# A change to a kernel

A Trainium2 kernel in Tile. Each change is traced through the code before it is run; then its result is given, and at the end why.

## The inputs

From the reference program:

~~~python
kernel_name = 'mk_macaron_d4_jaxref_r8_8adc66'
~~~

The reference program's inputs, by name, type and shape:

~~~text
L0_attn_x: float32 [4, 512, 128]
L0_attn_w_qkv: float32 [384, 128]
L0_attn_w_out: float32 [128, 128]
L0_attn_rel_emb: float32 [129, 8]
L0_ffn_input_patterns: float32 [1024, 128]
L0_ffn_process_input_weights: float32 [512, 1024]
L0_ffn_process_values: float32 [512, 64]
L0_ffn_output_input_weights: float32 [1024, 64]
L0_ffn_output_patterns: float32 [1024, 128]
L1_attn_Wq: float32 [128, 128]
L1_attn_Wk: float32 [128, 128]
L1_attn_Wv: float32 [128, 128]
L1_attn_Wo: float32 [128, 128]
L1_attn_Wb: float32 [128, 16]
L1_attn_bb: float32 [16]
L1_ffn_in_proj_w: float32 [384, 128]
L1_ffn_in_proj_b: float32 [384]
L1_ffn_out_proj_w: float32 [128, 128]
L1_ffn_out_proj_b: float32 [128]
L1_ffn_gate_w: float32 [8, 128]
L1_ffn_gate_b: float32 [8]
L1_ffn_expert_w: float32 [8, 128, 128]
L1_ffn_expert_b: float32 [8, 128]
L1_ffn_ln1_w: float32 [128]
L1_ffn_ln1_b: float32 [128]
L1_ffn_ln2_w: float32 [128]
L1_ffn_ln2_b: float32 [128]
L2_attn_Wqkv: float32 [384, 128]
L2_attn_Wout: float32 [128, 128]
L2_ffn_router_w: float32 [128, 8]
L2_ffn_router_b: float32 [8]
L2_ffn_w1: float32 [8, 128, 1024]
L2_ffn_b1: float32 [8, 1024]
L2_ffn_w2: float32 [8, 512, 128]
L2_ffn_b2: float32 [8, 128]
L3_attn_Wq: float32 [128, 128]
L3_attn_bq: float32 [128]
L3_attn_Wk: float32 [128, 128]
L3_attn_bk: float32 [128]
L3_attn_Wv: float32 [128, 128]
L3_attn_bv: float32 [128]
L3_attn_Wo: float32 [128, 128]
L3_attn_bo: float32 [128]
L3_ffn_wqkv: float32 [2, 128, 1536]
L3_ffn_q_scale: float32 [2, 64]
L3_ffn_k_scale: float32 [2, 64]
L3_ffn_wo: float32 [2, 512, 128]
L3_ffn_ln_g: float32 [2, 128]
L3_ffn_ln_b: float32 [2, 128]
L3_ffn_w1: float32 [2, 128, 682]
L3_ffn_b1: float32 [2, 682]
L3_ffn_w2: float32 [2, 341, 128]
L3_ffn_b2: float32 [2, 128]
~~~

## The kernel

This version passes the check below. Parts that the changes do not touch are left out, as marked.

~~~python
import math
from collections import deque
from contextlib import contextmanager
import numpy as np
import concourse.bass as bass
import concourse.tile as tile
from concourse import mybir
from concourse._compat import with_exitstack
from concourse.bass import ts
from concourse.masks import make_identity
F32, I32 = mybir.dt.float32, mybir.dt.int32
AF = mybir.ActivationFunctionType
ALU = mybir.AluOpType
AX = mybir.AxisListType
P = 128
B, S, D, H, HD = 4, 512, 128, 16, 8
NT = B * S // P
TB = S // P
NEG = -1.0e30
BIG = 3.0e38
GONE = -3.0e38
SC8 = 1.0 / math.sqrt(HD)
HID = int(D * 4 * 2 / 3)
HCH = [(0, 128), (128, 128), (256, HID - 256)]
KI, KP, KO = 128, 64, 128
SLOTS = NT + 7
class Columns:
    def __init__(self, blocks):
        self.at, self.n = {}, 0
        for name, width in blocks:
            self.at[name] = (self.n, self.n + width)
            self.n += width
    def __call__(self, t, name):
        a, b = self.at[name]
        return t[:, a:b]
    def pack(self, parts):
        out = np.zeros((P, self.n), np.float32)
        for name, (a, b) in self.at.items():
            v = np.asarray(parts[name])
            v = v.reshape(v.shape[0], -1)
# ... lines 41 to 47 stand in the diff
W0 = Columns([
    ("ip", 1024), ("piw", 8 * 512), ("pv", 4 * 64), ("oiw", 1024), ("op", 8 * 128),
    ("wqkv", 384), ("wo", 128), ("E", 512),
])
WS = Columns([
    ("1a_w", 400), ("1a_wo", 128),
    ("1f_wq", 128), ("1f_wk", 128), ("1f_wv", 128), ("1f_wo", 128), ("1f_bq", 1), ("1f_bk", 1),
    ("gate", 8), ("ew", 1024), ("eb", 128),
    ("2a_q", 128), ("2a_qs", 128), ("2a_k", 128), ("2a_ks", 128), ("2a_v", 128), ("2a_o", 128),
    ("2f_rw", 8),
])
WS3 = Columns([
    ("3a_q", 128), ("3a_qs", 128), ("3a_k", 128), ("3a_ks", 128), ("3a_v", 128), ("3a_o", 128),
    ("3a_bq", 1), ("3a_bqs", 1), ("3a_bk", 1), ("3a_bks", 1),
])
W2F = Columns([("w1", 1024), ("w2", 4 * 128), ("b1", 8), ("b2", 128)])
W3 = Columns([
    (f"{n}{l}", w)
    for l in range(2)
    for n, w in (
        ("wq", 512), ("wk", 512), ("wv", 512), ("wo", 512), ("w1", 2 * HID), ("w2", 384), ("tab", TB * 256),
# ... lines 69 to 78 left out
def tile_macaron(ctx, tc, x_in, const_in, vec_in, w0_in, ws_in, ws3_in, w2f_in, w3_in, out):
# ... lines 80 to 82 left out
    dram = ctx.enter_context(pool("dram", space=bass.MemoryType.DRAM))
    psum = {}
    @contextmanager
    def banks(name, **bufs):
        with pool(name, space=bass.MemoryType.PSUM) as p:
            psum["pool"], psum["bufs"] = p, bufs or {"s": 4, "t": 2, "m": 2}
            yield
    def bank(tag, name):
        n = 2 if tag in "kqd" else 1
        return psum["pool"].tile([P, n * 512], F32, tag=tag, name=name, bufs=psum["bufs"][tag])
    x = keep.tile([P, NT, D], F32, name="x")
# ... lines 94 to 97 left out
    for a, b in ((W0.at["ip"][0], W0.at["ip"][1]), (W0.at["piw"][0], W0.at["op"][1]), (W0.at["wqkv"][0], W0.n)):
# ... lines 99 to 109 left out
    def const(name):
        return CONST(cst, name)
    CT, ST, causal, kmask, kmax = const("CT"), const("ST"), const("causal"), const("kmask"), const("kmax")
    y = keep.tile([P, NT, D], F32, name="y")
    yT = keep.tile([P, B, S], F32, name="yT")
    yTf = yT.rearrange("p b s -> p (b s)")
    last_evac = [0]
    def evac(dst, src):
        last_evac[0] ^= 1
        if last_evac[0]:
            nc.scalar.copy(dst, src)
        else:
            nc.vector.tensor_copy(dst, src)
    def mm(dst, lhsT, rhs, start=True, stop=True):
        nc.tensor.matmul(dst, lhsT=lhsT, rhs=rhs, start=start, stop=stop)
    def transpose(dst, src):
        return nc.tensor.transpose(dst, src, ident[: src.shape[0], : src.shape[0]])
    def mm_in_order(dst, lhsT, rhs, start=True, stop=True):
        tc.keep_in_program_order(nc.tensor.matmul(dst, lhsT=lhsT, rhs=rhs, start=start, stop=stop))
    def transpose_in_order(dst, src):
        tc.keep_in_program_order(transpose(dst, src))
    def bcast(ap, n):
        return ap[:, :, None].to_broadcast([ap.shape[0], ap.shape[1], n])
    def rows(ap, n):
        return ap[:, None, :].to_broadcast([ap.shape[0], n, ap.shape[1]])
    def inverse_root(sb, dst, src, name, op, c, eng=None):
        n = src.shape[-1]
# ... lines 137 to 139 left out
        eng.tensor_scalar(xx, src, c, None, op)
        eng.tensor_scalar(yy.bitcast(I32), xx.bitcast(I32), -0.5, float(0x5F3759DF), ALU.mult, ALU.add)
        for i in range(3):
            to = dst if i == 2 else yy
            eng.tensor_mul(t, yy, yy)
            if eng is nc.vector:
                eng.scalar_tensor_tensor(t, t, -0.5, xx, ALU.mult, ALU.mult)
                eng.scalar_tensor_tensor(to, t, 1.5, yy, ALU.add, ALU.mult)
# ... lines 148 to 171 left out
    def statistics(src, b, eng=None):
        st = keep.tile([P, TB, 6], F32, tag="ln_st", name="ln_st", bufs=2)
        mv = keep.tile([P, TB, 2], F32, tag="ln_mv", name="ln_mv", bufs=3)
        r = keep.tile([P, TB], F32, tag="ln_r", name="ln_r", bufs=3)
        for t in range(TB):
            nc.vector.bn_stats(st[:, t, :], src[:, b * TB + t, :])
            nc.vector.bn_aggr(mv[:, t, :], st[:, t, :])
        inverse_root(keep, r, mv[:, :, 1], "ir4", ALU.add, 1e-5, eng or nc.gpsimd)
        return mv, r
    def scaled(dst, src, b, stats):
        mv, r = stats
        for t in range(b * TB, b * TB + TB):
            i = t - b * TB
            nc.vector.tensor_scalar(dst[:, t, :], src[:, t, :], mv[:, i, 0:1], r[:, i : i + 1], ALU.subtract, ALU.mult)
    def normalize(dst, src, b, eng=None):
        scaled(dst, src, b, statistics(src, b, eng))
    def turn(b):
        pt = bank("m", "pt_y")
        for t in range(TB):
            transpose_in_order(pt[:, ts(t, P)], y[:, b * TB + t, :])
        nc.scalar.copy(yT[:, b, :], pt)
    clock, chains = [0], []
    def chain(b):
        parts = deque()
        chains.append([b, clock[0], parts])
        return lambda gap, f, products=True: parts.append((gap, f, products))
# ... lines 198 to 202 left out
    def tick(busy=False):
        clock[0] += 1
        for c in list(chains):
            while c[2] and clock[0] >= c[1] + c[2][0][0] and not (busy and c[2][0][2]):
                busy |= c[2][0][2]
                run(c)
    def leave_normed(b, spare, gap, eng=None):
        st = []
        spare(1, lambda: st.append(statistics(x, b, eng)), False)
        def scale():
            scaled(y, x, b, st[0])
            ready.add(b)
        spare(gap, scale, False)
        spare(gap, lambda: turn(b))
# ... lines 217 to 221 left out
    def take(b):
        finish_chains(b)
        if b in ready:
            ready.discard(b)
            return True
        return False
# ... lines 228 to 231 left out
    def begin(sb):
        finish_chains()
        if ready:
            for b in range(B):
                begin_sequence(b)
        else:
            layernorm(sb, y, x)
            to_yT()
    def project_out(sb, o, rec, wo):
        ao = sb.tile([P, D], F32, tag="ao", name="ao", bufs=2)
        if rec is None:
            nc.vector.tensor_copy(ao, o)
        else:
            nc.vector.tensor_mul(
                ao.rearrange("p (h d) -> p h d", d=HD), o.rearrange("p (h d) -> p h d", d=HD), bcast(rec, HD)
            )
        pt = bank("t", "pt_o")
        transpose(pt[:, :D], ao)
        aoT = sb.tile([P, P], F32, tag="aoT", name="aoT", bufs=2)
        nc.scalar.copy(aoT, pt[:, :D])
        po = bank("m", "po")
        mm(po[:, :D], aoT, wo)
        return po[:, :D]
    def softmax_heads(sb, s, n):
        m = s.shape[1]
        mx = sb.tile([P, m], F32, tag="sm_mx", name="sm_mx")
        nc.vector.tensor_reduce(mx, s, AX.X, ALU.max)
        nc.vector.tensor_sub(s, s, bcast(mx, n))
        nc.scalar.activation(s, s, AF.Exp, scale=SC8)
        sm = sb.tile([P, m], F32, tag="sm_sm", name="sm_sm", bufs=2)
        nc.vector.tensor_reduce(sm, s, AX.X, ALU.add)
        nc.vector.reciprocal(sm, sm)
        return sm
    def softmax8(sb, lg):
        r = sb.tile([P, lg.shape[1]], F32, tag="s8", name="s8")
        nc.vector.tensor_reduce(r, lg, AX.X, ALU.max)
        nc.vector.tensor_sub(lg, lg, bcast(r, 8))
        nc.scalar.activation(lg, lg, AF.Exp)
        nc.vector.tensor_reduce(r, lg, AX.X, ALU.add)
        nc.vector.reciprocal(r, r)
        nc.vector.tensor_mul(lg, lg, bcast(r, 8))
    def first_max(sb, g, name):
# ... lines 274 to 276 left out
        nc.vector.tensor_reduce(m, g, AX.X, ALU.max)
        nc.vector.tensor_tensor(oh, g, bcast(m, 8), ALU.is_equal)
        nc.vector.tensor_mul(oh, oh, rows(const("rev"), n))
        nc.vector.tensor_reduce(m, oh, AX.X, ALU.max)
        nc.vector.tensor_tensor(oh, oh, bcast(m, 8), ALU.is_equal)
        return oh
    def l0_ffn(tag):
        with pool(tag) as sb:
            begin(sb)
            acc = sb.tile([P, 8, B], F32, name="acc")
            ip = W0(w0, "ip")
            for c in range(8):
                for b in range(B):
                    pa = bank("s", "pa")
                    mm(pa, ip[:, ts(c, P)], yT[:, b, :])
# ... lines 292 to 314 left out
            for half in range(2):
                pt = bank("t", "pt_a")
                for c in range(4):
                    transpose(pt[:B, ts(c, P)], acc[:, half * 4 + c, :])
                nc.vector.tensor_scalar_mul(ra[:, ts(half, 512)], pt[:B, :], 1.0 / S)
            w, _ = top(ra, 1024, KI, "in")
# ... lines 321 to 323 left out
            for c in range(8):
                mm(pp[:B, :], reprT[:, c, :], piw[:, c, :], c == 0, c == 7)
# ... lines 326 to 331 left out
            nc.scalar.activation(ea, pa, AF.Exp, bias=nm)
            sm = sb.tile([B, 1], F32, name="sm")
            pw = masked(w, ea, 512, "pw", accum_out=sm)
            nc.vector.reciprocal(sm, sm)
            nc.vector.tensor_scalar_mul(pw, pw, sm)
            pwT = columns(pw, 4, "pwT")
            pg = bank("m", "pg")
            pv = W0(w0, "pv").rearrange("p (c n) -> p c n", n=64)
            for c in range(4):
                mm(pg[:64, :B], pv[:, c, :], pwT[:, c, :], c == 0, c == 3)
            agg = sb.tile([64, B], F32, name="agg")
            nc.vector.tensor_copy(agg, pg[:64, :B])
            oa = sb.tile([B, 1024], F32, tag="ra", name="oa")
            oiw = W0(w0, "oiw")
            for half in range(2):
                po = bank("m", "po0")
                mm(po[:B, :], agg, oiw[:64, ts(half, 512)])
                nc.scalar.activation(oa[:, ts(half, 512)], po[:B, :], AF.Gelu)
            w, _ = top(oa, 1024, KO, "out")
            oT = columns(masked(w, oa, 1024, "osel"), 8, "oT")
            po = bank("m", "po1")
            op = W0(w0, "op").rearrange("p (c n) -> p c n", n=D)
            for c in range(8):
                mm(po[:B, :D], oT[:, c, :], op[:, c, :], c == 0, c == 7)
            o4 = sb.tile([B, D], F32, name="o4")
            nc.vector.tensor_copy(o4, po[:B, :D])
            pb = bank("m", "pb")
            selb = const("selb")
            for b in range(B):
                mm(pb[:, ts(b, D)], selb[:B, ts(b, P)], o4)
            for b in range(B):
# ... lines 363 to 459 stand in the diff
            mj = kmask[:, j : j + 1]
            if j % 2:
                nc.scalar.activation(km[:, j, :], src, AF.Identity, scale=mj)
            else:
                nc.vector.tensor_scalar_mul(km[:, j, :], src, mj)
        return km
    LEAD = 5
    VW = HD + 1
    MIX = dict(k=1, q=2, o=1, m=1)
    def marked_keys(sb, src, bias):
        km = sb.tile([P, 4, S], F32, tag="km", name="km", bufs=2)
        for j in range(4):
            mj, bj = kmask[:, j : j + 1], bias[:, j : j + 1]
            if j % 2:
                nc.scalar.activation(km[:, j, :], src, AF.Identity, scale=mj, bias=bj)
            else:
                nc.vector.tensor_scalar(km[:, j, :], src, mj, bj, ALU.mult, ALU.add)
        return km
    def attention_tiles(sb):
        vh, nm = [], []
        for i in range(2):
            v = sb.tile([P, TB, H * VW + 32 - VW], F32, tag=f"vh{i}", name=f"vh{i}")
            nc.gpsimd.memset(v, 1.0)
            vh.append(v)
            n = sb.tile([P, TB, P], F32, tag=f"nm{i}", name=f"nm{i}")
            nc.gpsimd.memset(n, 0.0)
            nm.append(n)
        return vh, nm
    def values(vh, b, wv, bias):
        pv = bank("m", "pv")
        for t in range(TB):
            mm_in_order(pv[:, ts(t, D)], yT[:, b, ts(t, P)], wv)
        b3 = bass.AP(bias.tensor, bias.offset, [list(bias.ap[0]), [0, TB], [HD, H], [1, HD]])
        nc.vector.tensor_add(
            vh[:, :, : H * VW].rearrange("p t (h c) -> p t h c", c=VW)[:, :, :, :HD],
            pv.rearrange("p (t h d) -> p t h d", h=H, d=HD), b3,
        )
    def dense_attention(sb, prepare, finish, wo, masked):
# ... lines 498 to 502 left out
        def seq(b):
            if b not in seqs:
                seqs[b] = {"vh": vhs[b % 2], "ao": sb.tile([P, TB, D], F32, tag="ao", name="ao", bufs=2)}
            return seqs[b]
        def maxima(step, half):
            (b, j), qt = units[step // TB], order[step % TB]
            qT, km = seqs[b]["q"], seqs[b]["k"]
            nk = (qt + 1) * P if masked else S
            pq = bank("q", "pq_at")
            for i in range(2):
                g = half * 2 + i
                mm_in_order(
                    pq[:, i * 512 : i * 512 + nk],
                    qT[32 * g : 32 * g + 32, ts(qt, P)], km[32 * g : 32 * g + 32, j, :nk],
                )
            nm = nms[j % 2]
            if not masked:
                a = nm[:, qt, 0:1]
                to = bass.AP(a.tensor, a.offset + 64 * half + HD * (j ^ 1), [list(a.ap[0]), [32, 2]])
                nc.vector.tensor_reduce(to, pq.rearrange("p (i n) -> p i n", i=2), AX.X, ALU.max)
                return
            for i in range(2):
                at = 64 * half + 32 * i + HD * (j ^ 1)
                s = sb.tile([P, S], F32, tag="s", name="s")
                nc.vector.tensor_tensor_reduce(
                    s[:, :nk], pq[:, i * 512 : i * 512 + nk], causal[:, S - nk :], 1.0, -BIG, ALU.add, ALU.max,
                    nm[:, qt, at : at + 1],
                )
        def queries(u):
            b, j = units[u]
            pm = bank("m", "pm_at")
            for qt in range(TB):
                transpose_in_order(pm[:, ts(qt, P)], nms[j % 2][:, qt, :])
            qx = sb.tile([P, S], F32, tag="qx", name="qx", bufs=2)
            nc.vector.tensor_add(qx, pm, seqs[b]["q"])
            qxs[u] = qx
        def scores(step, half):
            u, kt = step // TB, step % TB
            b, j = units[u]
            q0 = kt * P if masked else 0
            pk = bank("k", "pk_at").rearrange("p (i n) -> p i n", i=2)
            for i in range(2):
                g = half * 2 + i
                mm_in_order(
                    pk[:, i, q0:], seqs[b]["k"][32 * g : 32 * g + 32, j, ts(kt, P)], qxs[u][32 * g : 32 * g + 32, q0:]
                )
            return pk
        def weights(step, half, pk):
            q0 = step % TB * P if masked else 0
            PT = sb.tile([P, 2, S], F32, tag="PT", name="PT", bufs=4)
            nc.scalar.activation(PT[:, :, q0:], pk[:, :, q0:], AF.Exp, scale=SC8)
            if masked:
                d = PT[:, :, q0 : q0 + P]
# ... lines 556 to 558 left out
            PTs[step, half] = PT
        def with_values(step, half):
            u, kt = step // TB, step % TB
            b, j = units[u]
            q0 = kt * P if masked else 0
            if kt == 0 and half == 0:
                pos[u] = bank("o", "po_at")
            PT = PTs.pop((step, half))
            for i in range(2):
                g = half * 2 + i
                at = (4 * g + j) * VW
                mm_in_order(
                    pos[u][32 * g : 32 * g + 32, q0:], seqs[b]["vh"][:, kt, at : at + 32], PT[:, i, q0:],
                    kt == 0, kt == TB - 1,
                )
        def end(u):
            b, j = units[u]
            ao, oT = seqs[b]["ao"], oTs.pop(u)
# ... lines 577 to 580 left out
            rec = sb.tile([P, 16], F32, tag="rec", name="rec", bufs=2)
# ... lines 582 to 585 left out
        def output(b):
            pt = bank("m", "pt_ao")
            for t in range(TB):
                transpose_in_order(pt[:, ts(t, P)], seqs[b]["ao"][:, t, :])
            aoT = sb.tile([P, S], F32, tag="oT", name="aoT")
            nc.scalar.copy(aoT, pt)
            seqs[b]["aoT"] = aoT
        def project(b):
            po = bank("m", "po_ao")
# ... lines 595 to 612 left out
        for n in range(-LEAD, n_steps + 5):
            for half in range(2):
                pk = scores(n, half) if 0 <= n < n_steps else None
# ... lines 616 to 630 left out
    def l1_ffn(tag, xb):
        with pool(tag) as sb, banks(tag + "ps", **MIX):
# ... lines 633 to 635 left out
            def prepare(b, vh, seq):
# ... lines 637 to 640 left out
                def scale():
                    if not seq["ready"]:
                        scaled(y, x, b, seq.pop("stats"))
                def features():
                    if not seq["ready"]:
                        turn(b)
                def rotate():
# ... lines 648 to 650 left out
                    t2 = sb.tile([P, S], F32, tag="s", name="t2")
# ... lines 652 to 654 left out
                def queries():
                    pq = bank("m", "pq1")
                    mm_in_order(pq, WS(ws, "1f_wq"), seq["in"])
                    seq["q"] = sb.tile([P, S], F32, tag="qT", name="qT", bufs=2)
                    nc.scalar.activation(seq["q"], pq, AF.Identity, bias=bq)
                def keys():
                    pk = bank("m", "pk1")
                    mm_in_order(pk, WS(ws, "1f_wk"), seq["in"])
                    kT = sb.tile([P, S], F32, tag="kT", name="kT")
                    nc.scalar.copy(kT, pk)
                    seq["k"] = marked_keys(sb, kT, bkm)
# ... lines 666 to 675 left out
    def l1_experts(sb, b):
        yb, xb = y[:, ts(b, TB), :], x[:, ts(b, TB), :]
# ... lines 678 to 741 left out
    def l1_attn():
        with pool("l1a") as sb, banks("l1aps", d=2, m=3, o=1):
            w, wo = WS(ws, "1a_w"), WS(ws, "1a_wo")
            vms = []
            for i in range(2):
                vms.append(sb.tile([P, TB, 4, D], F32, name=f"vm{i}"))
# ... lines 748 to 764 left out
            def scale(b):
                qkv, vm = seqs[b]["qkv"], vms[b % 2]
                rn = sb.tile([P, TB * 32], F32, tag="rn", name="rn")
                nc.vector.tensor_reduce(rn, seqs[b].pop("sq").rearrange("p t (h d) -> p (t h) d", d=HD), AX.X, ALU.add)
                inverse_root(sb, rn, rn, "ir128", ALU.max, 1e-24)
                beta = sb.tile([P, TB, H], F32, tag="beta", name="beta")
                nc.vector.tensor_add(beta, qkv[:, :, 384:400], rows(VEC(vec, "1a_bb"), TB))
                nc.scalar.activation(beta, beta, AF.Sigmoid)
                qk = qkv[:, :, 0:256].rearrange("p t (h d) -> p t h d", d=HD)
                r4 = rn.rearrange("p (t h) -> p t h", t=TB)[:, :, :, None].to_broadcast([P, TB, 32, HD])
                nc.vector.tensor_mul(qk, qk, r4)
                for t in range(TB):
                    a = vm[:, t, 0, 0:1]
                    to = bass.AP(a.tensor, a.offset, [list(a.ap[0]), [32, 4], [D + HD, 4], [1, HD]])
                    nc.vector.tensor_mul(
                        to, qkv[:, t, 256:384].rearrange("p (g j d) -> p g j d", g=4, j=4),
                        beta[:, t, :].rearrange("p (g j) -> p g j", g=4)[:, :, :, None].to_broadcast([P, 4, 4, HD]),
                    )
# ... lines 783 to 795 left out
                PT = sb.tile([P, H, P], F32, tag="PT", name="PT", bufs=2)
# ... lines 797 to 838 left out
            def output(n):
                b, t = n // TB, n % TB
                pz = bank("m", "pz_1a")
                mm_in_order(pz[:, :D], steps.pop(n)["oT"], wo)
                xt = x[:, b * TB + t, :]
                nc.vector.tensor_add(xt, pz[:, :D], xt)
                if t == TB - 1:
                    leave_normed(b, chain(b), 4)
                    del seqs[b]
# ... lines 848 to 873 left out
            before = sb.tile([P, NT, 8], F32, name="before")
# ... lines 875 to 895 left out
            to = sb.tile([P, NT, 8], F32, name="to")
# ... lines 897 to 962 left out
    def l2_attn():
        with pool("l2a") as sb:
            begin(sb)
            for b in range(B):
# ... lines 967 to 972 left out
                    t2 = sb.tile([P, S], F32, tag="t2", name="t2")
# ... lines 974 to 1006 left out
                rec = softmax_heads(sb, s.rearrange("p t (h k) -> p (t h) k", k=32), 32)
                for t in range(TB):
# ... lines 1009 to 1011 left out
                    PT = sb.tile([P, 4, P], F32, tag="PT", name="PT", bufs=2)
                    evac(PT.rearrange("p a b -> p (a b)"), pt)
                    po = bank("m", "po_2a")
# ... lines 1015 to 1017 left out
                    pr = project_out(sb, po[:, :D], rec[:, ts(t, H)], WS(ws, "2a_o"))
                    xt = x[:, b * TB + t, :]
                    nc.vector.tensor_add(xt, pr, xt)
    def l3_attn():
        with pool("l3a") as sb:
            with banks("l3apa", **MIX):
                def prepare(b, vh, seq):
# ... lines 1025 to 1029 left out
                    def second(n):
                        p2 = bank("m", "p2")
                        mm_in_order(p2, WS3(ws3, f"3a_{n}s"), yT[:, b, :])
                        t2 = sb.tile([P, S], F32, tag="t2", name="t2", bufs=2)
# ... lines 1034 to 1042 left out
                def finish(b, pr):
                    xb = x[:, ts(b, TB), :]
# ... lines 1045 to 1048 left out
    def l3_ffn(w3, tag, first):
        with pool(tag) as sb, banks(tag + "ps", d=3, m=2):
# ... lines 1051 to 1062 left out
            def pair(name):
# ... lines 1064 to 1082 left out
            def project(step):
# ... lines 1084 to 1089 left out
                pv = bank("m", "pv3")
# ... lines 1091 to 1095 left out
                t2 = sb.tile([P, 16, 64], F32, tag="t2", name="t2")
                by_head = lambda v: v.rearrange("p (i h) d -> p i h d", i=2)
                over = lambda v: v[:, :, None, :].to_broadcast([P, 2, 8, v.shape[2]])
# ... lines 1099 to 1117 left out
            def to_features(step):
# ... lines 1119 to 1126 left out
                qT = sb.tile([P, 4, P], F32, tag="qT", name="qT", bufs=3)
# ... lines 1128 to 1133 left out
            def weights(step):
                u, t = step // TB, step % TB
                qT, kT = s_state[step].pop("qT"), u_state[u]["kT"]
                ps = pair("ps3")
                for fc in range(4):
                    for w in range(2):
                        for r in range(2):
                            at = r * 512 + fc * P
# ... lines 1142 to 1147 left out
                mask = const("m3") if t else const("m3f")
# ... lines 1149 to 1152 left out
            def exponentials(step):
                s, nm = s_state[step]["s"], s_state[step].pop("nm")
                sm = sb.tile([P, 8], F32, tag="sm", name="sm", bufs=2)
                for i in range(8):
                    si = s[:, i, :]
                    act(si, si, AF.Exp, bias=nm[:, i : i + 1], accum_out=sm[:, i : i + 1])
                nc.vector.reciprocal(sm, sm)
                nc.gpsimd.tensor_mul(s, s, bcast(sm, P))
            def turn_weights(step):
                s = s_state[step].pop("s")
                pt = pair("pt3")
                for i in range(8):
                    transpose_in_order(pt[:, ts(i, P)], s[:, i, :])
                PT = sb.tile([P, 8, P], F32, tag="PT", name="PT", bufs=2)
                act_copy(PT.rearrange("p h n -> p (h n)"), pt)
                s_state[step]["PT"] = PT
            def with_values(step):
                u, t = step // TB, step % TB
                st = s_state[step]
                PT = st["PT"]
                po = bank("m", "po3")
                for fc in range(4):
                    for w, v in enumerate((st["vb"], st["v"])):
                        for r in range(2):
                            h = 2 * fc + r
                            mm_in_order(
                                po[64 * r : 64 * r + 64, fc * P + w * 64 : fc * P + w * 64 + 64],
                                v[:, ts(h, 64)], PT[:, r * 4 + fc, ts(w, 64)],
                            )
                if t == 0:
                    u_state[u]["oT"] = sb.tile([P, 4, S], F32, tag="oT", name="oT")
                nc.vector.tensor_copy(u_state[u]["oT"][:, :, ts(t, P)], po.rearrange("p (c n) -> p c n", n=P))
                s_state.pop(step - 1, None)
            def attended(u):
# ... lines 1187 to 1189 left out
                for fc in range(4):
                    mm_in_order(pz, W(l, "wo").rearrange("p (c n) -> p c n", n=D)[:, fc, :], oT[:, fc, :], fc == 0, fc == 3)
                z = yT[:, b, :]
# ... lines 1193 to 1196 left out
            def mean(u):
                h2 = u_state[u]["h2"]
                pm = bank("m", "pm")
                mm_in_order(pm, onesm, h2)
# ... lines 1201 to 1204 left out
            def variance(u):
                sq = u_state[u].pop("sq")
                pv = bank("m", "pvar")
                for t in range(TB):
                    mm_in_order(pv[:, 2 * t : 2 * t + 2], sq[:, ts(t, P)], onesm[:, 0:2])
                rs = sb.tile([P, TB], F32, tag="rs", name="rs", bufs=2)
                nc.vector.tensor_copy(rs, pv[:, : 2 * TB].rearrange("p (t i) -> p t i", i=2)[:, :, 0])
                inverse_root(sb, rs, rs, "ir4", ALU.add, 1e-5, nc.gpsimd)
                dg = tmp("dg")
                nc.vector.scalar_tensor_tensor(
                    dg.rearrange("p (t n) -> p t n", n=P), rows(ident, TB), float(D), bcast(rs, P), ALU.mult, ALU.mult
                )
                u_state[u]["dg"] = dg
            def normed(u):
# ... lines 1219 to 1221 left out
                mm_in_order(pb, onesm, u_state[u].pop("dg"))
                nc.vector.tensor_mul(h2, h2, pb)
                nc.vector.tensor_scalar(h2, h2, W(l, "lg"), W(l, "lb"), ALU.mult, ALU.add)
            def hidden(u, c):
                l, b = units[u]
                at, n = HCH[c]
# ... lines 1228 to 1230 left out
                p = pair("pag")
                mm_in_order(p[:n, 0:512], w1[:, HID + at : HID + at + n], h2)
                mm_in_order(p[:n, 512:1024], w1[:, at : at + n], h2)
# ... lines 1234 to 1238 left out
            def close_unit(u):
# ... lines 1240 to 1242 left out
                z = yT[:, b, :]
                pz = bank("m", "pz2")
                for c, (_, n) in enumerate(HCH):
                    mm_in_order(pz, w2[:n, c, :], hh[:n, c, :], c == 0, c == 2)
                nc.vector.scalar_tensor_tensor(z, pz, W(l, "b2"), z, ALU.add, ALU.add)
                del u_state[u]
            def leave(b):
                pt = bank("m", "pt_z")
                for t in range(TB):
                    transpose_in_order(pt[:, ts(t, P)], yT[:, b, ts(t, P)])
                xb = x[:, ts(b, TB), :].rearrange("p t d -> p (t d)")
                nc.vector.scalar_tensor_tensor(xb, pt, 0.5, xb, ALU.mult, ALU.add)
                if first:
                    leave_normed(b, chain(b), 4)
                else:
                    nc.sync.dma_start(out[:, ts(b, TB), :], x[:, ts(b, TB), :])
            if first:
                for l in range(2):
                    tab = W(l, "tab").rearrange("p (t n) -> p t n", t=TB)
                    nc.vector.tensor_mul(tab, tab, rows(VEC(vec, f"3f_s{l}"), TB))
            parts = [
                (attended, 10, 2), (mean, 10, 4), (variance, 11, 0), (normed, 11, 4), (lambda u: hidden(u, 0), 12, 2),
                (lambda u: hidden(u, 1), 12, 3), (lambda u: hidden(u, 2), 12, 5), (close_unit, 13, 2),
                (lambda u: leave(units[u][1]) if units[u][0] else None, 13, 5),
            ]
            later = {}
            for u in range(len(units)):
                for f, after, place in parts:
                    later.setdefault((u * TB + after, place), []).append((f, u))
                later.setdefault((u * TB - 2, 0), []).append((norm_unit, u))
                later.setdefault((u * TB - 1, 0), []).append((open_unit, u))
            for n in range(-2, n_steps + 14):
                for place, (part, lag) in enumerate((
                    (project, 0), (exponentials, 4), (to_features, 2), (weights, 3), (turn_weights, 5), (with_values, 6)
                )):
                    for f, u in later.pop((n, place), ()):
                        f(u)
                    if 0 <= n - lag < n_steps:
                        part(n - lag)
                    tick()
            assert not later, later
    with pool("ws") as wp:
        ws = wp.tile([P, WS.n], F32, name="ws")
# ... lines 1286 to 1292 stand in the diff
        with pool("l1x") as xb:
            l1_ffn("l1f", xb)
            l1_attn()
            l1_ffn("l1g", xb)
            l2_ffn("l2f")
        with banks("ps2"):
            l2_attn()
        l2_ffn("l2g")
    l3_ffn(w3, "l3f", True)
    l3_attn()
    l3_ffn(w3, "l3g", False)
def _constants():
    f = np.float32
    p = np.arange(P)
    pos = np.arange(S, dtype=f)
# ... lines 1308 to 1317 stand in the diff
    selb = np.zeros((B, B, P), f)
    selb[np.arange(B), np.arange(B), :] = 1.0
    perm = np.zeros((P, P), f)
    perm[p, p ^ 1] = 1.0
# ... lines 1322 to 1328 stand in the diff
        "bd8": (f8[:, None] == f8[None, :]).astype(f),
        "pm2": (p[:, None] // 64 == f8[None, :] % 2).astype(f),
        "pm4": (p[:, None] // 32 == f8[None, :] % 4).astype(f),
        "perm": perm, "kmask": ((p[:, None] % 32) // HD == np.arange(4)[None, :]).astype(f),
        "kmax": -((p[:, None] % 32) == HD * (np.arange(4)[None, :] ^ 1)).astype(f),
        "rev": np.broadcast_to(8.0 - np.arange(8), (P, 8)), "selb": selb,
        "iota": np.broadcast_to(np.arange(128), (P, 128)), "row1": p[:, None] * NT + np.arange(NT)[None, :] + 1,
        "spare": (p + B * S + 1)[:, None], "lower8": np.broadcast_to(np.tri(8, 8, -1)[None], (P, 8, 8)),
    })
def _rotary_tables():
    f = np.float32
    half = np.arange(0, 64, 2, dtype=f)
    inv = (f(1.0) / np.power(f(10000.0), half / f(64))).astype(f)
    t = np.arange(S, dtype=f)
    freqs = (t[:, None] * inv[None, :]).astype(f)
    freqs = np.concatenate([freqs, freqs], -1).astype(np.float64)
    base = ((half + f(0.4 * 64)) / f(1.4 * 64)).astype(f).astype(np.float64)
    power = (t - S // 2).astype(np.float64) / 32.0
    scale = base[None, :] ** power[:, None]
    scale = np.concatenate([scale, scale], -1)
    sign = np.where(np.arange(64) < 32, -1.0, 1.0)[None, :]
    c, s = np.cos(freqs), np.sin(freqs) * sign
    tabs = np.stack([8 * c * scale, c / scale, 8 * s * scale, s / scale], 1).astype(f)
# ... lines 1352 to 1354 left out
def _layouts(d):
    p1 = np.arange(D) ^ 1
    col = lambda v: v.reshape(-1, 1)
    qkv0 = d["L0_attn_w_qkv"]
    E = np.zeros((H, HD, H, 32), np.float32)
    for h in range(H):
        E[h, :, h, :] = d["L0_attn_rel_emb"][33:65].T
    w0 = W0.pack({
        "ip": d["L0_ffn_input_patterns"].T, "piw": _chunks(d["L0_ffn_process_input_weights"].T),
        "pv": _chunks(d["L0_ffn_process_values"]), "oiw": d["L0_ffn_output_input_weights"].T,
        "op": _chunks(d["L0_ffn_output_patterns"]), "wqkv": qkv0.T, "wo": d["L0_attn_w_out"].T,
        "E": E.reshape(D, H * 32),
# ... lines 1367 to 1389 left out
    sw = (np.arange(64) + 32) % 64
    tab = _rotary_tables()
    w3, scales = {}, []
    for l in range(2):
# ... lines 1394 to 1400 left out
        parts = {
            "wq": q, "wk": k, "tab": tab, "wv": qkv[:, 1024:1536],
            "wo": _chunks(d["L3_ffn_wo"][l]), "w1": d["L3_ffn_w1"][l], "w2": _chunks(w2p),
# ... lines 1404 to 1406 left out
        w3 |= {f"{n}{l}": v for n, v in parts.items()}
# ... lines 1408 to 1413 left out
    x = d["L0_attn_x"].reshape(NT, P, D).transpose(1, 0, 2)
    arrays = {
        "x": x, "const": _constants(), "vec": vec, "w0": w0, "ws": WS.pack(ws), "ws3": WS3.pack(ws3),
# ... lines 1417 to 1419 left out
def kernel(**inputs):
# ... lines 1421 to 1424 left out
    args = [
        nc.dram_tensor(n, a.shape, mybir.dt.from_np(a.dtype), kind="ExternalInput").ap() for n, a in arrays.items()
    ]
    args.append(nc.dram_tensor("out_0_dram", (P, NT, D), F32, kind="ExternalOutput").ap())
# ... lines 1429 to 1433 left out
~~~

## The check

Each version is built for the chip and then run in the instruction-level simulator with its race detector on. The run must end, and the outputs must be finite and agree with the reference within bounds. A version can fail by a data race, a semaphore race, a deadlock, NaN or inf, wrong values, a read of memory that it has not written, or a refusal by the build. The simulator fills memory that was never written with NaN and refuses most reads of bytes that still belong to an earlier tile. Tile gives a tile its slot at its first write; tiles of one tag take their slots in the order in which the code first writes them, while other ready work may be reordered; a deadlock over slots is found when the kernel is built. The race detector takes semaphore waits and drains, with what follows from them, as order. Queue order serves between TensorE's matmuls and transposes, except in the row-tile case below; on another engine it does not order a compute instruction's write after an earlier compute instruction's read, whatever the distance. It also counts as data races, when nothing orders them, two engines on one PSUM bank and 32-partition quadrant, reads included; two matmuls from different row tiles of one tiling mode into one bank and quadrant; and two Pool instructions in which different Q7 cores both read or both write the same 16 partitions, the cores being counted from each operand's start partition. A wait on an engine's compute instruction covers its earlier compute instructions. Most reads of SBUF or PSUM bytes last written under another tensor's name are refused, padding included.

## Change 1, to the kernel above

~~~diff
--- before.py
+++ after.py
@@ -41,7 +41,7 @@
             out[: v.shape[0], a : a + v.shape[1]] = v
         return out
 CONST = Columns([
-    ("CT", S), ("ST", S), ("causal", S), ("m0", 64), ("m0f", 64), ("m2", 32), ("m3", 128), ("m3f", 128),
+    ("CT", S), ("ST", S), ("causal", S), ("m0o", 32), ("m2", 32), ("m3", 128), ("m3f", 128),
     ("m1", 128), ("bd8", 128), ("pm2", 128), ("pm4", 128), ("perm", 128), ("kmask", 4), ("kmax", 4),
     ("rev", 8), ("selb", 4 * 128), ("iota", 128), ("row1", NT), ("spare", 1), ("lower8", 64),
 ])
@@ -363,97 +363,157 @@
                 xb = x[:, ts(b, TB), :]
                 nc.vector.scalar_tensor_tensor(xb, rows(pb[:, ts(b, D)], TB), 0.5, xb, ALU.mult, ALU.add)
     def l0_attn():
-        with pool("l0a") as sb:
-            begin(sb)
+        pin = tc.keep_in_program_order
+        with pool("l0a") as sb, banks("l0aps", d=2, m=3, o=1):
             wqkv, wo, E = W0(w0, "wqkv"), W0(w0, "wo"), W0(w0, "E")
-            zero = sb.tile([1, 16], F32, name="zero")
-            nc.gpsimd.memset(zero, 0.0)
+            qes, v2s, kms = [], [], []
+            for i in range(3):
+                qes.append(sb.tile([P, H, 64], F32, name=f"qe{i}"))
+                nc.gpsimd.memset(qes[i], NEG)
+            for i in range(2):
+                v2s.append(sb.tile([P, 16, 8, 2 * VW], F32, name=f"v2{i}"))
+                nc.gpsimd.memset(v2s[i], 0.0)
+                nc.gpsimd.memset(v2s[i][0:64, :, :, HD : HD + 1], 1.0)
+                nc.gpsimd.memset(v2s[i][64:128, :, :, VW + HD : 2 * VW], 1.0)
+                kms.append(sb.tile([P, 4, 32 + S], F32, name=f"km{i}"))
+                nc.gpsimd.memset(kms[i][:, :, 0:32], 0.0)
+            skews = []
             for b in range(B):
+                skews.append(dram.tile([1, 32 + S * 1024], F32, tag=f"skew{b}", name=f"skew{b}"))
+                nc.sync.dma_start(skews[b][:, 0:32], qes[0][0:1, 0, 32:64])
+            stats, qT, steps, rel, ao, aoT = {}, {}, {}, {}, {}, {}
+            def stat(b):
+                stats[b] = None if take(b) else statistics(x, b, None if b else nc.vector)
+            def scale(b):
+                if stats[b]:
+                    scaled(y, x, b, stats[b])
+            def features(b):
+                if stats[b]:
+                    turn(b)
+            def queries(b):
                 pq = bank("m", "pq")
-                mm(pq, wqkv[:, 0:128], yT[:, b, :])
-                qT = sb.tile([P, S], F32, tag="qT", name="qT", bufs=2)
-                nc.scalar.copy(qT, pq)
-                skew = dram.tile([1, 16 + S * 512], F32, tag="skew", name="skew", bufs=2)
-                nc.scalar.dma_start(skew[:, 0:16], zero)
+                mm_in_order(pq, wqkv[:, 0:128], yT[:, b, :])
+                qT[b] = sb.tile([P, S], F32, tag="qT", name="qT", bufs=3)
+                pin(nc.scalar.copy(qT[b], pq))
+            def relative(n):
+                b, t = n // TB, n % TB
+                pe = bank("m", "pe")
+                mm_in_order(pe, qT[b][:, ts(t, P)], E)
+                qe, pe3 = qes[n % 3][:, :, 0:32], pe.rearrange("p (h o) -> p h o", o=32)
+                if t == 0:
+                    pin(nc.vector.tensor_add(qe, pe3, rows(const("m0o"), H)))
+                else:
+                    pin(nc.scalar.copy(qe, pe3))
+                at = 32 + t * P * 1024
+                nc.sync.dma_start(
+                    skews[b][0, at : at + P * 1024].rearrange("(p n) -> p n", p=P), qes[n % 3].rearrange("p h o -> p (h o)")
+                )
+            def relative_by_key(n):
+                b, t = n // TB, n % TB
+                rel[n] = sb.tile([P, 1024], F32, tag="rel", name="rel", bufs=5)
+                flat = skews[b][0, 0:1]
+                for c in range(4):
+                    src = bass.AP(flat.tensor, flat.offset + 31 + (t * P + 32 * c) * 1024, [[1023, 32], [1, 1024]])
+                    nc.sync.dma_start(rel[n][32 * c : 32 * c + 32, :], src)
+            def keys(b):
+                pk = bank("m", "pk")
+                mm_in_order(pk, wqkv[:, 128:256], yT[:, b, :])
+                for j in range(4):
+                    to, mj = kms[b % 2][:, j, 32:], kmask[:, j : j + 1]
+                    if j % 2:
+                        pin(nc.scalar.activation(to, pk, AF.Copy, scale=mj))
+                    else:
+                        pin(nc.vector.tensor_scalar_mul(to, pk, mj))
+            def values(b, n4):
+                pv = bank("m", "pv")
+                for i in range(4):
+                    n = n4 * 4 + i
+                    m = 64 if n else 32
+                    for a in range(0, P, m):
+                        k = max(32 * n - 32, 0)
+                        mm_in_order(pv[a : a + m, ts(i, D)], yT[:, b, k : k + m], wqkv[:, 256:384])
+                to = v2s[b % 2][:, ts(n4, 4), :, :].rearrange("p n g c -> p (n g) c")
+                src = pv.rearrange("p (n g d) -> p n g d", g=2, d=HD)
+                if n4 % 2:
+                    for h in range(2):
+                        pin(nc.scalar.copy(to[64 * h : 64 * h + 64, :, VW * h : VW * h + HD], src[64 * h : 64 * h + 64, :, h, :]))
+                else:
+                    a = const("pm2")
+                    mask = bass.AP(a.tensor, a.offset, [list(a.ap[0]), [0, 32], [HD, 2], [1, HD]])
+                    pin(nc.vector.tensor_mul(to.rearrange("p n (g c) -> p n g c", c=VW)[:, :, :, :HD], src, mask))
+            def scores(n):
+                b, t = n // TB, n % TB
+                pg = bank("d", "pg0")
+                for c in range(4):
+                    for g in range(4):
+                        k = 32 * (t * 4 + c)
+                        mm_in_order(
+                            pg[32 * c : 32 * c + 32, ts(g, 256)].rearrange("p (j k) -> p j k", k=64),
+                            qT[b][32 * g : 32 * g + 32, k : k + 32], kms[b % 2][32 * g : 32 * g + 32, :, k : k + 64],
+                        )
+                s = sb.tile([P, H, 64], F32, tag="s", name="s", bufs=4)
+                mx = sb.tile([P, H], F32, tag="mx", name="mx", bufs=3)
+                pin(nc.vector.tensor_add(s.rearrange("p h k -> p (h k)"), pg, rel.pop(n)))
+                pin(nc.vector.tensor_reduce(mx, s, AX.X, ALU.max))
+                nc.gpsimd.tensor_sub(s, s, bcast(mx, 64))
+                steps[n] = s
+            def exponentials(n):
+                pin(nc.scalar.activation(steps[n], steps[n], AF.Exp, scale=SC8))
+            def turn_weights(n):
+                s = steps[n].rearrange("p (a h) k -> p a (h k)", h=2)
+                pt = bank("d", "pt0")
+                for i in range(8):
+                    transpose_in_order(pt[:, ts(i, P)], s[:, i, :])
+                PT = sb.tile([P, 8, P], F32, tag="PT", name="PT", bufs=2)
+                pin(nc.scalar.copy(PT.rearrange("p a b -> p (a b)"), pt))
+                steps[n] = PT
+            def with_values(n):
+                b, t = n // TB, n % TB
+                PT = steps.pop(n)
+                po = bank("o", "po_l0")
+                for hp in range(8):
+                    for c in range(4):
+                        mm_in_order(
+                            po[32 * c : 32 * c + 32, ts(hp, 2 * VW)], PT[:, hp, ts(c, 32)], v2s[b % 2][:, t * 4 + c, hp, :]
+                        )
+                o = po[:, : H * VW].rearrange("p (h c) -> p h c", c=VW)
+                rec = sb.tile([P, H], F32, tag="rec", name="rec", bufs=2)
+                pin(nc.vector.reciprocal(rec, o[:, :, HD]))
+                if t == 0:
+                    ao[b] = sb.tile([P, TB, D], F32, tag="ao", name="ao", bufs=2)
+                pin(nc.vector.tensor_mul(ao[b][:, t, :].rearrange("p (h d) -> p h d", d=HD), o[:, :, :HD], bcast(rec, HD)))
+            def turn_sums(b):
+                pt = bank("m", "pt_o")
                 for t in range(TB):
-                    pe = bank("m", "pe")
-                    mm(pe, qT[:, ts(t, P)], E)
-                    qe = sb.tile([P, 512], F32, tag="qe", name="qe", bufs=2)
-                    evac(qe, pe)
-                    at = 16 + t * P * 512
-                    nc.sync.dma_start(skew[0, at : at + P * 512].rearrange("(p n) -> p n", p=P), qe)
-                rel = sb.tile([P, TB, 544], F32, tag="rel", name="rel")
-                flat = skew[0, 0:1]
-                for c in range(4):
-                    src = bass.AP(flat.tensor, flat.offset + 15 + c * 32 * 512, [[511, 32], [P * 512, TB], [1, 544]])
-                    nc.sync.dma_start(rel[32 * c : 32 * c + 32, :, :], src)
-                pk = bank("m", "pk")
-                mm(pk, wqkv[:, 128:256], yT[:, b, :])
-                km = sb.tile([P, 4, 32 + S], F32, tag="km", name="km")
-                nc.gpsimd.memset(km[:, :, 0:32], 0.0)
-                for j in range(4):
-                    if j % 2:
-                        nc.scalar.activation(km[:, j, 32:], pk, AF.Copy, scale=kmask[:, j : j + 1])
-                    else:
-                        nc.vector.tensor_scalar_mul(km[:, j, 32:], pk, kmask[:, j : j + 1])
-                v2 = sb.tile([P, 16, D], F32, tag="v2", name="v2")
-                for n4 in range(4):
-                    pv = bank("t", "pv")
-                    for i in range(4):
-                        n = n4 * 4 + i
-                        for half in range(2):
-                            if n == 0:
-                                for lo in range(2):
-                                    a = 64 * half + 32 * lo
-                                    mm(pv[a : a + 32, ts(i, D)], yT[:, b, 0:32], wqkv[:, 256:384])
-                            else:
-                                a = 64 * half
-                                mm(pv[a : a + 64, ts(i, D)], yT[:, b, 32 * n - 32 : 32 * n + 32], wqkv[:, 256:384])
-                    nc.vector.tensor_mul(
-                        v2[:, ts(n4, 4), :], pv.rearrange("p (n d) -> p n d", d=D), rows(const("pm2"), 4)
-                    )
-                for pair in range(TB // 2):
-                    relm = sb.tile([P, 2, 1024], F32, tag="relm", name="relm")
-                    sall = sb.tile([P, 2, 1024], F32, tag="s", name="s")
-                    for t2 in range(2):
-                        t = pair * 2 + t2
-                        r0 = rel[:, t, 0:1]
-                        over = bass.AP(r0.tensor, r0.offset, [list(r0.ap[0]), [32, H], [1, 64]])
-                        mask = const("m0f") if t == 0 else const("m0")
-                        nc.gpsimd.tensor_add(relm[:, t2, :].rearrange("p (h k) -> p h k", k=64), over, rows(mask, H))
-                    for g in range(4):
-                        pg = bank("s", "pg0")
-                        for t2 in range(2):
-                            for c in range(4):
-                                n = (pair * 2 + t2) * 4 + c
-                                mm(
-                                    pg[32 * c : 32 * c + 32, ts(t2, 256)].rearrange("p (j k) -> p j k", k=64),
-                                    qT[32 * g : 32 * g + 32, ts(n, 32)],
-                                    km[32 * g : 32 * g + 32, :, 32 * n : 32 * n + 64],
-                                )
-                        nc.vector.tensor_add(
-                            sall[:, :, ts(g, 256)], pg.rearrange("p (t n) -> p t n", t=2), relm[:, :, ts(g, 256)]
-                        )
-                    rec = softmax_heads(sb, sall.rearrange("p t (h k) -> p (t h) k", k=64), 64)
-                    for t2 in range(2):
-                        t = pair * 2 + t2
-                        PT = sb.tile([P, 8, P], F32, tag="PT", name="PT")
-                        for q4 in range(2):
-                            pt = bank("t", "pt0")
-                            for i in range(4):
-                                transpose(pt[:, ts(i, P)], sall[:, t2, ts(q4 * 4 + i, P)])
-                            evac(PT[:, ts(q4, 4), :].rearrange("p a b -> p (a b)"), pt)
-                        po = bank("m", "po_l0")
-                        for hp in range(8):
-                            for c in range(4):
-                                mm(
-                                    po[32 * c : 32 * c + 32, ts(hp, 16)],
-                                    PT[:, hp, ts(c, 32)],
-                                    v2[:, t * 4 + c, ts(hp, 16)],
-                                )
-                        pr = project_out(sb, po[:, :D], rec[:, ts(t2, H)], wo)
-                        xt = x[:, b * TB + t, :]
-                        nc.vector.tensor_add(xt, pr, xt)
+                    transpose_in_order(pt[:, ts(t, P)], ao[b][:, t, :])
+                aoT[b] = sb.tile([P, S], F32, tag="aoT", name="aoT", bufs=2)
+                pin(nc.scalar.copy(aoT[b], pt))
+            def output(b):
+                po = bank("m", "po")
+                for t in range(TB):
+                    mm_in_order(po[:, ts(t, D)], aoT[b][:, ts(t, P)], wo)
+                xb = x[:, ts(b, TB), :].rearrange("p t d -> p (t d)")
+                pin(nc.vector.tensor_add(xb, po, xb))
+                leave_normed(b, chain(b), 4)
+            parts = [
+                (stat, -9, 4), (scale, -8, 4), (features, -7, 4), (queries, -6, 4), (keys, -4, 4),
+                (lambda b: values(b, 0), -3, 4), (lambda b: values(b, 1), -2, 4), (lambda b: values(b, 2), -1, 4),
+                (lambda b: values(b, 3), 0, 4), (turn_sums, 7, 4), (output, 7, 6),
+            ]
+            stages = (
+                (scores, 0), (exponentials, 1), (relative, -4), (turn_weights, 2), (None, 0), (with_values, 3),
+                (relative_by_key, -3),
+            )
+            for n in range(-9, NT + 4):
+                for place, (part, lag) in enumerate(stages):
+                    if part and 0 <= n - lag < NT:
+                        part(n - lag)
+                    for f, at, when in parts:
+                        b, rest = divmod(n - at, TB)
+                        if place == when and not rest and 0 <= b < B:
+                            f(b)
+                    if n >= 0 or place == 0:
+                        tick()
     def masked_keys(sb, src):
         km = sb.tile([P, 4, S], F32, tag="km", name="km", bufs=2)
         for j in range(4):
@@ -1286,7 +1346,8 @@
         nc.sync.dma_start(ws, ws_in)
         with banks("ps0"):
             l0_ffn("l0f")
-            l0_attn()
+        l0_attn()
+        with banks("ps1"):
             l0_ffn("l0g")
         w3 = keep.tile([P, WA], F32, tag="wa", name="w3")
         nc.sync.dma_start(w3[:, : W3.n], w3_in)
@@ -1308,10 +1369,9 @@
     inv = (f(1.0) / np.power(f(10000.0), np.arange(0, HD, 2, dtype=f) / f(HD))).astype(f)
     ang = (pos[None, :] * inv[(p % HD) // 2][:, None]).astype(f).astype(np.float64)
     i, k = np.arange(P)[:, None], np.arange(S)[None, :]
+    k32, k128 = np.arange(32)[None, :], np.arange(128)[None, :]
     i32, i64 = (p % 32)[:, None], (p % 64)[:, None]
-    k64, k32, k128 = np.arange(64)[None, :], np.arange(32)[None, :], np.arange(128)[None, :]
-    m0 = (k64 > i32) & (k64 <= i32 + 32)
-    m0f = m0 & ((p[:, None] >= 32) | (k64 >= 32))
+    m0o = (p[:, None] < 32) & (k32 < 31 - i32)
     f8 = np.arange(128) // HD
     m3 = np.where(k128 < 64, k128 >= i64, k128 - 64 <= i64)
     m3f = m3 & ((p[:, None] >= 64) | (k128 >= 64))
@@ -1322,7 +1382,7 @@
     return CONST.pack({
         "CT": np.cos(ang), "ST": np.sin(ang) * np.where(p % 2 == 0, -1.0, 1.0)[:, None],
         "causal": np.where(k <= i + S - P, 0.0, NEG),
-        "m0": np.where(m0, 0.0, NEG), "m0f": np.where(m0f, 0.0, NEG),
+        "m0o": np.where(m0o, NEG, 0.0),
         "m2": np.where(k32 <= i32, 0.0, NEG),
         "m3": np.where(m3, 0.0, NEG), "m3f": np.where(m3f, 0.0, NEG),
         "m1": (i <= np.arange(P)[None, :]).astype(f),
~~~

### Trace

1. Hunks in order.
- CONST: `m0`, `m0f` give way to `m0o`, 32 columns.
- `l0_attn`: own PSUM pool `banks("l0aps", d=2, m=3, o=1)`; persistent tiles `qe0..2`, `v20..1`, `km0..1`; DRAM `skew{b}` of 32 + 512·1024 floats; stage functions driven by a loop n = -9..19.
- Driver: `l0_attn()` leaves `ps0`; `l0g` gets `ps1`.
- `_constants`: `m0o = (p < 32) & (k32 < 31 - i32)`, packed as NEG where true.

2. PSUM space. `n = 2 if tag in "kqd" else 1`: d is 2 bufs × 2 banks = 4, m is 3, o is 1. The total is 8 of 8 banks, and `ps0` is closed before `l0_attn()` opens its pool.

3. SBUF per partition in `l0a`, bytes: qe 3×4096 = 12288; v2 2×(16·8·18·4 = 9216) = 18432; km 2×8704 = 17408; qT 3×2048 = 6144; rel 5×4096 = 20480; s 4×4096 = 16384; PT 2×4096 = 8192; ao 4096; aoT 4096; mx and rec under 1 KiB. About 106 KiB. The removed block held qT 4096, qe 4096, rel 8704, km 8704, v2 8192, relm 8192, s 8192, PT 4096, about 55 KiB. The sizes of `keep` and CONST tiles depend partly on lines left out (`WA`), so the total cannot be formed.

4. Skew read: is every byte written, and is the relative term aligned? `relative(n)` writes row r = t·128 + p at 32 + r·1024. `relative_by_key` reads partition i of chunk c from 31 + (t·128 + 32c)·1024 + 1023·i, length 1024, which is row r's start minus (1 + i). Column h·64 + k therefore holds row r element h·64 + k − 1 − i. For 0 ≤ k − 1 − i < 32 this is `qe[h, o]`, the window i < k ≤ i + 32 of the old `m0`. For k ≤ i it falls in columns 32..63 of head h − 1 or of row r − 1, which `memset(qes[i], NEG)` set and nothing overwrites. For r = 0, i = 0 the first address is 31, inside `skews[b][:, 0:32]`, filled from `qes[0][0:1, 0, 32:64]`. Highest address for t = 3, c = 3, i = 31: 31 + 480·1024 + 31·1023 + 1023 = 524287, below 524320. Row r − 1 of an earlier tile was written one step before. `relative(m)` is traced at n = m − 4, its read at n = m − 3.

5. First-block mask. For t = 0, p < 32, keys with k < 32 are the zero pad: k = o + 1 + i < 32 gives o < 31 − i, which is `m0o`. The kept entry o = 31 − i is k = 32, key 0.

6. Tile lifetimes by trace position. `kms[b % 2]`: `keys(2)` at n = 4, after `scores(3)` at n = 3. `v2s[0]`: `values(2, 0)` at n = 5 overwrites blocks 0..3, last read by `with_values(0)` at n = 3; `values(2, 3)` at n = 8 follows `with_values(3)` at n = 6. `rel`: written at m − 3 place 6, read at m place 0, at most 3 live of 5. `s`: m to m + 2, 3 of 4. `qT[b]`: 4b − 6 to 4b + 3, 3 of 3; `qT[3]` at n = 6 follows the release of `qT[0]` at n = 3. `turn_sums(3)` and `output(3)` fall at n = 19, inside `range(-9, 20)`, after `with_values(15)` at n = 18. No slot cycle shows in these counts.

7. `values`: n = 0 uses m = 32, four writes from keys 0..31 covering all 128 partitions; n > 0 uses two writes of 64. All contract over 128 partitions, one row tile. The odd branch copies into columns 0..7 (partitions 0..63) and 9..16 (partitions 64..127); the other columns keep the memset 0.0, and the ones at columns 8 and 17 are untouched. In the even branch `pm2[p, f] = (p // 64 == f // 8 % 2)` read with steps [8, 2], [1, 8] gives the same pattern. Each VectorE op has one PSUM input. `po[:, :144]` is fully written by 8 × 4 matmuls of 18 columns.

8. `scores`: which bank does each matmul hit? `pg = bank("d", "pg0")` is [128, 1024] fp32, two banks of 512. The output is `pg[32c : 32c + 32, ts(g, 256)]`: g = 0 columns 0..255 and g = 1 columns 256..511 are bank 0; g = 2, 3 are bank 1. The operands are `qT[b][32g : 32g + 32, ...]` and `kms[...][32g : 32g + 32, ...]`, so the row tile is g and the column tile is c. For n = 0, c = 0 the inner loop issues row tile 0 into bank 0, quadrant 0, then row tile 1 into bank 0, quadrant 0, then row tiles 2 and 3 into bank 1, quadrant 0. All are 32×32 tiles, one tiling mode. The same pairs recur for c = 1..3 and for every n up to 15.

9. Is the pair g = 0, g = 1 ordered? The removed code took `pg = bank("s", "pg0")` inside `for g in range(4)`, one PSUM tile and bank per row tile; that separation is gone. `dense_attention` writes `pq[:, i * 512 : ...]`, a full bank per row tile. Here both writes go to one tile on disjoint columns, on one engine, through `mm_in_order`, which calls `tc.keep_in_program_order`: this fixes queue order and adds no semaphore in the printed lines. No other instruction stands between the two. The Trainium skill, "PSUM — Partial Sum Buffer", states that different row tiles may not access one bank at the same time, that software must synchronise them, and that such writes into one bank and quadrant raised the collision error when measured. The Trainium skill, "TensorE: Matmul & The Clock Gate", adds that matmuls on distinct row groups start within a few ns of each other. The check excludes queue order across row tiles and counts this pair as a data race.

10. Remaining places. `with_values` and `turn_weights` use all 128 rows, one row tile. `nc.gpsimd.tensor_sub(s, s, ...)` starts every operand at partition 0. The memsets `v2s[i]` whole and then `v2s[i][64:128, ...]` are both Pool writes: counted from the start partition, core 0 of the last writes partitions 64..79, which core 4 wrote in the first and which overlap in bytes. A wait from Tile on that overlap would order those two; the second memset, `[0:64]`, shares no partitions with the third. This stays a possible race, of the same class. `leave_normed` at n = 19 leaves a chain that `l0g` finishes in `begin`; `finish_chains` is left out.

11. Weighing. Indices, masks, bank count and slot counts close. The row-tile conflict of steps 8 and 9 is present on every schedule, at the first `scores(0)`, before any output is formed. The Pool memsets would come earlier but are only possible and fall in the same class. SBUF growth of about 50 KiB could not be totalled. The forecast is a data race on banks of `pg0` between row tiles g = 0 and g = 1.

Verdict before the run: it fails with a data race (chance of passing: 10 in 100).

### Result

The version failed with a data race.

~~~text
PsumBankConflict: PSUM bank conflict (core 0): PE WRITE(pg0_731) and the earlier PE WRITE(pg0_731) both use PSUM bank 3, partitions 0-31, and nothing orders them: the earlier instruction is PE instruction #144 and engine PE is only synchronized with PE instructions through #126. PSUM collision: two Tensor Engine matmuls from different row tiles (stationary operands at SBUF partitions 0 and 32, tiling mode 32x32) write the same PSUM bank quadrant (partitions 0-31 and 0-31) without ordering. The PE array runs different row tiles of one tiling mode concurrently; on trn2 this is NRT error 1004 (PSUM_COLLISION) at 4 or more fp32 columns per matmul and silently wrong sums at 1-2 columns.
Prior Instruction I-732 :  PE Matmult out=[dt.float32@pg0_731_set:[[1024, 32], [1, 256]]] in=[dt.float32@km0_542_set:[[2176, 32], [544, 4], [1, 64]], dt.float32@qT_593_set:[[512, 32], [1, 32]]] start_tensor_calc=True stop_tensor_calc=True tile_size=(32, 32) tile_position=(0, 0) 
Current Instruction I-733 :  PE Matmult out=[dt.float32@pg0_731_set+256:[[1024, 32], [1, 256]]] in=[dt.float32@km0_542_set+69632:[[2176, 32], [544, 4], [1, 64]], dt.float32@qT_593_set+16384:[[512, 32], [1, 32]]] start_tensor_calc=True stop_tensor_calc=True tile_size=(32, 32) tile_position=(32, 0) 
~~~

## Trying a fix

Steps 8 and 9 found it: I-732 and I-733 are g = 0 and g = 1 of `scores(0)` at c = 0, at offsets 0 and 256 of `pg0_731`, both in bank 3, partitions 0-31, with row tiles 0 and 32. Each row tile needs its own bank.

~~~diff
--- before.py
+++ after.py
@@ -444,15 +444,21 @@
             def scores(n):
                 b, t = n // TB, n % TB
-                pg = bank("d", "pg0")
+                pgs = [bank("d", f"pg{h}") for h in range(2)]
                 for c in range(4):
                     for g in range(4):
                         k = 32 * (t * 4 + c)
                         mm_in_order(
-                            pg[32 * c : 32 * c + 32, ts(g, 256)].rearrange("p (j k) -> p j k", k=64),
+                            pgs[g // 2][32 * c : 32 * c + 32, g % 2 * 512 : g % 2 * 512 + 256].rearrange("p (j k) -> p j k", k=64),
                             qT[b][32 * g : 32 * g + 32, k : k + 32], kms[b % 2][32 * g : 32 * g + 32, :, k : k + 64],
                         )
                 s = sb.tile([P, H, 64], F32, tag="s", name="s", bufs=4)
                 mx = sb.tile([P, H], F32, tag="mx", name="mx", bufs=3)
-                pin(nc.vector.tensor_add(s.rearrange("p h k -> p (h k)"), pg, rel.pop(n)))
+                r = rel.pop(n)
+                for h in range(2):
+                    pin(nc.vector.tensor_add(
+                        s[:, ts(h, 8), :].rearrange("p (i j) k -> p i (j k)", i=2),
+                        pgs[h].rearrange("p (i n) -> p i n", i=2)[:, :, :256],
+                        r[:, ts(h, 512)].rearrange("p (i n) -> p i n", i=2),
+                    ))
                 pin(nc.vector.tensor_reduce(mx, s, AX.X, ALU.max))
                 nc.gpsimd.tensor_sub(s, s, bcast(mx, 64))
~~~

Each of the four row tiles now writes the first 256 columns of its own bank, and the unread halves stay unread. PSUM stays at 8 banks, SBUF is unchanged. Both `d` slots are taken per `scores`, so `turn_weights` waits for a VectorE add; that add needs only earlier work, so no slot cycle shows. The memsets of `v2s` and later stages, not yet proven, remain the main risk. Chance of passing: 80 in 100.

The patched version passed the check.

The pass confirms that a bank for each row tile removes the conflict, and that slots and left-out lines admit the patch; the patched version was not run on a chip. It cures the fault. It has a price in slots: `scores` takes both `d` slots and half of each bank stays unread, so it and `turn_weights` wait on each other's evacuation, and one VectorE add becomes two. The check flags no other place in `l0_attn`.

## Why change 1 failed

The rule that decides the case stands in the message and in the Trainium skill, "PSUM — Partial Sum Buffer": different row tiles may not access one bank and quadrant at once, and software must synchronise them. `mm_in_order` gave queue order only. Before the change, `pg = bank("s", "pg0")` inside the loop over `g` gave each row tile its own bank.

A chip would meet the fault: both sources give error 1004 at 4 or more fp32 columns, and these matmuls write 256 (not run on a chip).

The trace in hindsight. The forecast was right, by the real cause: steps 8 and 9 decided it, and they hold. Step 3 left the space total open on left-out lines; the build accepted it. Step 9 limited "adds no semaphore" to printed lines; the message confirms it. Step 10 doubted the `v2s[i]` memsets: the patched version leaves them as they were and passed, so the checker does not object to them as scheduled; the chip is not run. Step 10 also left open the left-out `finish_chains`; the failing run stopped before `l0g`, and the patched version ran through it and passed.

To carry over. When a change packs matmul outputs from different row tiles (operands of 32 or 64 rows at different start partitions) into one PSUM tile, divide each fp32 column offset by 512 and check that no two row tiles of one tiling mode write one bank and output quadrant without a semaphore wait or drain that orders them. Queue order on TensorE does not separate them.
